# A change to a kernel

A Trainium2 kernel in Tile. Each change is traced through the code before it is run; then its result is given, and at the end why.

## The inputs

From the reference program:

~~~python
kernel_name = 'mk_cond_seq_d4_seqx_r4_36b2bd'
~~~

The reference program's inputs, by name, type and shape:

~~~text
x: float32 [64, 64, 256]
cond_256: float32 [64, 64]
L0_cond_norm_w: float32 [256, 64]
L0_cond_up_w: float32 [2048, 256]
L0_cond_down_w: float32 [256, 1024]
L1_cond_attn_gamma_w: float32 [256, 64]
L1_cond_attn_beta_w: float32 [256, 64]
L1_cond_W_q: float32 [256, 256]
L1_cond_W_k: float32 [256, 256]
L1_cond_W_v: float32 [256, 256]
L1_cond_W_o: float32 [256, 256]
L1_cond_attn_alpha_w: float32 [256, 64]
L1_cond_ffn_gamma_w: float32 [256, 64]
L1_cond_ffn_beta_w: float32 [256, 64]
L1_cond_gate_w: float32 [1024, 256]
L1_cond_hidden_w: float32 [1024, 256]
L1_cond_out_w: float32 [256, 1024]
L1_cond_out_b: float32 [256]
L1_cond_ffn_alpha_w: float32 [256, 64]
L2_cond_weight: float32 [256]
L2_cond_bias: float32 [256]
L2_cond_lin_w: float32 [256, 64]
L2_cond_lin_b: float32 [256]
L3_cond_Wd: float32 [128, 256]
L3_cond_bd: float32 [128]
L3_cond_Wu: float32 [256, 128]
L3_cond_bu: float32 [256]
L3_cond_Wdd: float32 [32768, 64]
L3_cond_bdd: float32 [32768]
L3_cond_Wdu: float32 [32768, 64]
L3_cond_bdu: float32 [32768]
~~~

## The kernel

This version passes the check below.

~~~python
from contextlib import ExitStack
import concourse.bass as bass
import concourse.tile as tile
from concourse import mybir
from concourse.masks import make_identity
from concourse._compat import with_exitstack
F32 = mybir.dt.float32
F32R = mybir.dt.float32r
BF16 = mybir.dt.bfloat16
AF = mybir.ActivationFunctionType
ALU = mybir.AluOpType
AX = mybir.AxisListType
PSUM = bass.MemoryType.PSUM
DRAM = bass.MemoryType.DRAM
P = 128
NB = 64
L = 64
D = 256
NTOK = NB * L
T = 512
NBLK = NTOK // T
BB = T // L
TT = T // P
FF = 1024
BN = 128
X1 = 5
MAGIC = 12582912.0
V_NORM, V_AG, V_AB, V_AA, V_FG, V_FB, V_FA, V_LIN = range(8)
@with_exitstack
def tile_kernel(ctx: ExitStack, tc, xT, x, condT, cw, upT, downT, qkvT, woT, ghT, outT_w,
                vecs, rows, g1, g2, gb, out):
    nc = tc.nc
    const = ctx.enter_context(tc.tile_pool(name="const", bufs=1))
    wts = ctx.enter_context(tc.tile_pool(name="wts", bufs=1))
    main = ctx.enter_context(tc.tile_pool(name="main", bufs=1))
    dram = ctx.enter_context(tc.tile_pool(name="dram", bufs=1, space=DRAM))
    x1d = dram.tile([NTOK, D], F32, name="x1d")
    x2d = dram.tile([NTOK, D], F32, name="x2d")
    alphad = dram.tile([3, NB, D], F32, name="alphad")
    s1d = dram.tile([2, NB, 128, BN], F32, name="s1d")
    s2d = dram.tile([2, NB, 64, D], F32, name="s2d")
    pools = {}
    side = ExitStack()
    pools["kv"] = side.enter_context(tc.tile_pool(name="kv", bufs=1, side="right"))
    phase = ExitStack()
    pools["a"] = phase.enter_context(tc.tile_pool(name="a", bufs=1))
    pools["ps"] = phase.enter_context(tc.tile_pool(name="psa", bufs=1, space=PSUM))
    pools["tags"] = dict(mm=8)
    uid = [0]
    def bank(tag):
        uid[0] += 1
        tags = pools["tags"]
        if tag not in tags:
            tag = "mm"
        return pools["ps"].tile([P, 512], F32, tag=tag, bufs=tags[tag], name=f"{tag}_{uid[0]}")
    def banks(tag, n):
        uid[0] += 1
        return pools["ps"].tile([P, n, 512], F32, tag=tag, bufs=pools["tags"][tag], name=f"{tag}_{uid[0]}")
    def block(name):
        return main.tile([P, TT, D], F32, tag="x1", bufs=X1, name=name)
    def tok(ap, i):
        return ap[i * T:(i + 1) * T, :].rearrange("(t p) d -> p t d", p=P)
    def mm3(out, l, r, first, last):
        nc.tensor.matmul(out, lhsT=l[0], rhs=r[0], start=first, stop=False)
        nc.tensor.matmul(out, lhsT=l[0], rhs=r[1], start=False, stop=False)
        nc.tensor.matmul(out, lhsT=l[1], rhs=r[0], start=False, stop=last)
    def b3(ap):
        return ap.rearrange("p (b l) -> p b l", l=L)
    ordered = ExitStack()
    ordered.enter_context(tc.manual_schedule(engines={mybir.EngineType.PE, mybir.EngineType.Activation, mybir.EngineType.DVE, mybir.EngineType.Pool}))
    ident = const.tile([P, P], F32, name="ident")
    make_identity(nc, ident)
    nhalf = const.tile([P, TT], F32, name="nhalf")
    nc.gpsimd.memset(nhalf, -0.5)
    ct = const.tile([P, NB], F32, name="ct")
    cwn = main.tile([64, D], F32, tag="st", bufs=2, name="cwn")
    nc.sync.dma_start(out=ct[0:64], in_=condT)
    nc.sync.dma_start(out=cwn, in_=cw[:, V_NORM, :])
    nc.sync.dma_start(out=ct[64:128], in_=condT)
    gl = pools["a"].tile([P, NB], F32, name="gl")
    cv = const.tile([P, 8, 2, NB], F32, name="cv")
    vc = const.tile([P, 7, 2], F32, name="vc")
    w2 = const.tile([P, 2], F32, name="w2")
    par = const.tile([P, 2], F32, name="par")
    def bc(v, c, i):
        return cv[:, v, c, i * BB:(i + 1) * BB].unsqueeze(2).broadcast_to([P, BB, L])
    def cond_vector(cwv):
        pb = bank("mm")
        for c in range(2):
            nc.tensor.matmul(pb[:, c * NB:(c + 1) * NB], lhsT=cwv[:, c * P:(c + 1) * P], rhs=ct[0:64],
                             start=True, stop=True)
        return pb[:, 0:2 * NB].rearrange("p (c b) -> p c b", c=2)
    def cond_norm():
        nc.vector.tensor_scalar(cv[:, V_NORM], cond_vector(cwn), 1.0, None, ALU.add)
        nc.vector.tensor_scalar(gl, ct, 0.1, None, ALU.mult)
    crest = {}
    def cond_load():
        nc.sync.dma_start(out=vc, in_=vecs)
        bo = crest["bo"] = main.tile([NB, D], F32, tag="xg", bufs=2, name="bo")
        nc.sync.dma_start(out=bo, in_=rows[0:1, :].broadcast_to([NB, D]))
        for v0 in (1, 5):
            n = min(4, 8 - v0)
            cwt = crest[v0] = main.tile([64, 4, D], F32, tag="x1", bufs=X1, name=f"cwt{v0}")
            nc.sync.dma_start(out=cwt[:, :n], in_=cw[:, v0:v0 + n, :])
    def cond_rest():
        part = const.tile([P, 1], mybir.dt.int32, name="part")
        nc.gpsimd.iota(part, pattern=[[0, 1]], base=0, channel_multiplier=1)
        pbit = const.tile([P, 1], mybir.dt.int32, name="pbit")
        nc.vector.tensor_scalar(pbit, part, 16, None, ALU.bitwise_and)
        pf = const.tile([P, 1], F32, name="pf")
        nc.vector.tensor_copy(pf, pbit)
        nc.vector.tensor_scalar(par[:, 1:2], pf, 1.0 / 16.0, None, ALU.mult)
        nc.vector.tensor_scalar(par[:, 0:1], pf, -1.0 / 16.0, 1.0, ALU.mult, ALU.add)
        nc.vector.tensor_tensor(w2, vc[:, 1, :], vc[:, 1, :], ALU.mult)
        bo = crest["bo"]
        al = main.tile([NB, 3, D], F32, tag="xn", bufs=1, name="al")
        for v0 in (1, 5):
            n = min(4, 8 - v0)
            cwt = crest[v0]
            for v in range(v0, v0 + n):
                src = cond_vector(cwt[:, v - v0])
                if v != V_LIN:
                    nc.vector.tensor_copy(cv[:, v], src)
                    continue
                th = main.tile([P, 2, NB], F32, tag="st", bufs=2, name="th")
                for c in range(2):
                    nc.scalar.activation(th[:, c], src[:, c], AF.Tanh, bias=vc[:, 3, c:c + 1])
                    nc.vector.tensor_scalar(th[:, c], th[:, c], vc[:, 2, c:c + 1], vc[:, 1, c:c + 1],
                                            ALU.add, ALU.mult)
                    nc.vector.tensor_scalar(cv[:, v, c], th[:, c], vc[:, 2, c:c + 1], None, ALU.add)
            for i, v in enumerate((V_AA, V_FA)):
                if v0 <= v < v0 + n:
                    pb = bank("mm")
                    nc.tensor.matmul(pb[:NB, :D], lhsT=ct[0:64], rhs=cwt[:, v - v0], start=True, stop=True)
                    nc.vector.tensor_copy(al[:, i], pb[:NB, :D])
        nc.vector.tensor_tensor(al[:, 2], al[:, 1], bo, ALU.mult)
        nc.gpsimd.dma_start(out=alphad.rearrange("v b d -> b v d"), in_=al)
    class Splitter:
        def __init__(self, *jobs):
            self.todo = [(hi, lo, src.rearrange("(c p) n -> p c n", p=P), c, slice(j, j + step))
                         for hi, lo, src, kc, n, step in jobs for c in range(kc) for j in range(0, n, step)]
            self.there = []
        def load(self):
            if self.todo:
                hi, lo, v, c, js = self.todo.pop(0)
                uid[0] += 1
                st = main.tile([P, 512], F32, tag="st", bufs=2, name=f"st{uid[0]}")[:, :js.stop - js.start]
                nc.sync.dma_start(out=st, in_=v[:, c, js])
                self.there.append((hi[:, c, js], lo[:, c, js], st))
        def turn(self):
            if self.there:
                hi, lo, st = self.there.pop(0)
                nc.scalar.copy(hi, st)
                nc.vector.tensor_tensor(lo, st, hi.bitcast(F32), ALU.subtract)
            self.load()
    def two(pool, name, kc, n):
        return [pool.tile([P, kc, n], F32R, name=f"{name}{k}") for k in range(2)]
    qkv = two(wts, "qkv", 2, 3 * D)
    wo = two(wts, "wo", 2, D)
    def rsqrt(ss, scale, eps, name, n=TT):
        ms = main.tile([P, TT], F32, tag="ms", bufs=2, name=f"ms_{name}")
        nc.gpsimd.tensor_scalar(ms[:, :n], ss, scale, eps, ALU.mult, ALU.add)
        rs = main.tile([P, TT], F32, tag="rs", bufs=2, name=f"rs_{name}")
        nc.gpsimd.tensor_tensor(rs[:, :n], ms[:, :n], nhalf[:, :n], ALU.pow)
        return rs
    def rms(xb, name):
        ss = main.tile([P, TT], F32, tag="ss", bufs=2, name=f"ss{name}")
        for t in range(TT):
            junk = main.tile([P, D], F32, tag="junk", bufs=1, name=f"junk{name}_{t}")
            nc.scalar.activation(junk, xb[:, t], AF.Square, accum_out=ss[:, t:t + 1])
        return rsqrt(ss, 1.0 / D, 1e-6, name)
    def parts(name):
        return [main.tile([P, 2, T], F32R, tag=k, bufs=2, name=f"{k}{name}") for k in ("xh", "xl")]
    def split(hl, c, xs, eng=None):
        nc.scalar.copy(hl[0][:, c], xs)
        (eng or nc.vector).tensor_tensor(hl[1][:, c], xs, hl[0][:, c].bitcast(F32), ALU.subtract)
    def norm_tm(xb, rs, name):
        xn = main.tile([P, TT, D], F32, tag="xn", bufs=1, name=f"xn{name}")
        for t in range(TT):
            nc.vector.tensor_scalar(xn[:, t], xb[:, t], rs[:, t:t + 1], None, ALU.mult)
        return xn, parts(name)
    def norm_turn(xn, hl, i, c, vg, vb):
        pt = bank("mm")
        for t in range(TT):
            nc.tensor.transpose(pt[:, t * P:(t + 1) * P], xn[:, t, c * P:(c + 1) * P], ident)
        uid[0] += 1
        xg = main.tile([P, T], F32, tag="xg", bufs=2, name=f"xg{uid[0]}")
        nc.vector.tensor_tensor(b3(xg), b3(pt), bc(vg, c, i), ALU.mult)
        nc.gpsimd.tensor_tensor(b3(xg), b3(xg), bc(vb, c, i), ALU.add)
        return lambda: split(hl, c, xg, nc.gpsimd)
    def norm_fm(*args):
        norm_turn(*args)()
    def load_rows(which, tag, i):
        at = pools["bc"].tile([P, TT, D], F32, tag=tag, bufs=1, name=f"rows{which}_{i}")
        for h in range(2):
            src = alphad[which, i * BB:(i + 1) * BB, :].rearrange("(t h) d -> h t d", h=2)[h:h + 1]
            nc.sync.dma_start(out=at[h * 64:(h + 1) * 64], in_=src.broadcast_to([64, TT, D]))
        return at
    GC = 512
    gen_left = [(g, sd, k) for g, sd in ((g1, s1d), (g2, s2d)) for k in range(16384 // (2 * GC))]
    gen_loaded, gen_made = [], []
    def gen_load():
        if gen_left:
            g, sd, k = gen_left.pop(0)
            ks = slice(k * 2 * GC, (k + 1) * 2 * GC)
            uid[0] += 1
            gt = pools["a"].tile([P, 2 * GC], F32, tag="gt", bufs=4, name=f"gt{uid[0]}")
            nc.sync.dma_start(out=gt, in_=g[:, ks])
            gen_loaded.append((gt, sd.rearrange("s b x y -> b s (x y)")[:, :, ks]))
    def gen_make():
        if gen_loaded:
            gt, dst = gen_loaded.pop(0)
            pb = [bank("gen") for _ in range(2)]
            for s, c in ((0, 0), (1, 1), (0, 1), (1, 0)):
                h = slice(s * 64, (s + 1) * 64)
                nc.tensor.matmul(pb[s][c * 64:(c + 1) * 64], lhsT=gl[h], rhs=gt[h, c * GC:(c + 1) * GC],
                                 start=True, stop=True, tile_position=(64 * s, 64 * c))
            gen_made.append((pb, dst))
    def gen_store():
        if gen_made:
            pb, dst = gen_made.pop(0)
            uid[0] += 1
            stg = pools["a"].tile([P, 2, GC], F32, tag="stg", bufs=2, name=f"stg{uid[0]}")
            for s in range(2):
                nc.scalar.copy(stg[:, s], pb[s])
            for c in range(2):
                nc.gpsimd.dma_start(out=dst[:, :, c * GC:(c + 1) * GC], in_=stg[c * 64:(c + 1) * 64])
    def l0(hooks):
        pool = pools["a"]
        up = two(pool, "up", 2, 2 * FF)
        wq = pool.tile([P, 8, D], BF16, name="wq")
        sa = const.tile([P, 2], F32, name="sa")
        sb = const.tile([P, 4], F32, name="sb")
        wm = sb[:, 1:2]
        blk, til = {}, {}
        ups = {}
        def load_up(j, queue):
            js = slice(j * 512, (j + 1) * 512)
            ups[j] = main.tile([P, 2, 512], F32, tag="x1", bufs=X1, name=f"upst{j}")
            queue.dma_start(out=ups[j], in_=upT.rearrange("(c p) n -> p c n", p=P)[:, :, js])
        def split_half(j, c):
            js = slice(j * 512, (j + 1) * 512)
            st = ups[j]
            nc.scalar.copy(up[0][:, c, js], st[:, c])
            (nc.vector if c == 0 else nc.gpsimd).tensor_tensor(up[1][:, c, js], st[:, c],
                                                              up[0][:, c, js].bitcast(F32), ALU.subtract)
        def ternary():
            dv = downT.rearrange("(f p) d -> p f d", p=P)
            ones = main.tile([P, P], F32, tag="junk", bufs=1, name="ones")
            nc.gpsimd.memset(ones, 1.0)
            wd = [block(f"wd{j}") for j in range(2)]
            for j in range(2):
                nc.sync.dma_start(out=wd[j], in_=dv[:, 4 * j:4 * j + 4, :])
                wj = main.tile([P, 4, D], F32, tag="xn", bufs=1, name=f"wj{j}")
                nc.scalar.activation(wj, wd[j], AF.Abs, accum_out=sa[:, j:j + 1])
            til["wd"] = wd
            til["ones"] = ones
        def ternary_rest():
            wd, ones = til.pop("wd"), til.pop("ones")
            nc.vector.tensor_tensor(sb[:, 0:1], sa[:, 0:1], sa[:, 1:2], ALU.add)
            pb = bank("mm")
            nc.tensor.matmul(pb[:, 0:1], lhsT=ones, rhs=sb[:, 0:1], start=True, stop=True)
            nc.vector.tensor_scalar(sb[:, 1:2], pb[:, 0:1], 1.0 / (FF * D), 1e-5, ALU.mult, ALU.max)
            nc.vector.reciprocal(sb[:, 2:3], sb[:, 1:2])
            for j in range(2):
                wj = main.tile([P, 4, D], F32, tag="xn", bufs=1, name=f"wk{j}")
                nc.vector.tensor_scalar(wj, wd[j], sb[:, 2:3], MAGIC, ALU.mult, ALU.add)
                nc.vector.tensor_scalar(wj, wj, -MAGIC, 1.0, ALU.add, ALU.min)
                nc.vector.tensor_scalar(wq[:, 4 * j:4 * j + 4, :], wj, -1.0, None, ALU.max)
        def prep_load(i):
            xf = pool.tile([P, 2, T], F32, tag="xf", bufs=1, name=f"xf{i}")
            nc.sync.dma_start(out=xf, in_=xT.rearrange("(c p) t -> p c t", p=P)[:, :, i * T:(i + 1) * T])
            xt = block(f"xt{i}")
            nc.sync.dma_start(out=xt, in_=tok(x, i))
            blk[i] = [xt, xf, parts(f"l0_{i}"), None]
        def prep_part(i, c):
            xf, hl = blk[i][1:3]
            xs = main.tile([P, T], F32, tag="xg", bufs=2, name=f"xs{i}_{c}")
            nc.vector.tensor_tensor(b3(xs), b3(xf[:, c]), bc(V_NORM, c, i), ALU.mult)
            split(hl, c, xs)
        def prep_scale(i):
            blk[i][1] = rms(blk[i][0], f"l0_{i}")
        def upper(n, ch, part=None):
            i, t = divmod(n, TT)
            xt, rs, (xh, xl), _ = blk[i]
            ts = slice(t * P, (t + 1) * P)
            if ch == 0 and part != "rest":
                til[n] = pool.tile([P, FF], F32, tag="h", bufs=2, name=f"h{n}")
            h = til[n]
            if part != "rest":
                til[n, ch] = pg, pv = bank("up"), bank("up")
                for dst, off in ((pg, FF), (pv, 0)):
                    o = slice(off + ch * 512, off + (ch + 1) * 512)
                    for c in range(2):
                        mm3(dst, (xh[:, c, ts], xl[:, c, ts]), (up[0][:, c, o], up[1][:, c, o]), c == 0, c == 1)
            if part == "products":
                return
            pg, pv = til.pop((n, ch))
            g = pool.tile([P, 512], F32, tag="g", bufs=2, name=f"g{n}_{ch}")
            nc.scalar.activation(g, pg, AF.Gelu, scale=rs[:, t:t + 1])
            nc.vector.scalar_tensor_tensor(h[:, ch * 512:(ch + 1) * 512], pv, rs[:, t:t + 1], g,
                                           ALU.mult, ALU.mult)
        def quant(n):
            h = til[n]
            am = pool.tile([P, 4], F32, tag="am", bufs=4, name=f"am{n}")
            nc.vector.tensor_reduce(am[:, 0:1], h, AX.X, ALU.max, apply_absolute_value=True)
            nc.vector.tensor_scalar(am[:, 1:2], am[:, 0:1], 1e-5, 1.0 / 127.0, ALU.max, ALU.mult)
            nc.vector.reciprocal(am[:, 2:3], am[:, 1:2])
            nc.vector.tensor_scalar(h, h, am[:, 2:3], MAGIC, ALU.mult, ALU.add)
            q = pool.tile([P, FF], BF16, tag="q", bufs=2, name=f"q{n}")
            nc.vector.tensor_scalar(q, h, -MAGIC, 127.0, ALU.add, ALU.min)
            qt = pool.tile([P, 8, P], BF16, tag="qt", bufs=3, name=f"qt{n}")
            nc.sync.dma_start_transpose(out=qt, in_=q)
            til[n] = (am, qt)
        def lower(n):
            i, t = divmod(n, TT)
            am, qt = til.pop(n)
            if t == 0:
                blk[i][3] = block(f"x1_{i}")
            xt, x1 = blk[i][0], blk[i][3]
            nc.vector.tensor_scalar(am[:, 3:4], am[:, 1:2], wm, None, ALU.mult)
            py = bank("mm")
            for f in range(8):
                nc.tensor.matmul(py[:, :D], lhsT=qt[:, f, :], rhs=wq[:, f, :], start=f == 0, stop=f == 7)
            nc.vector.scalar_tensor_tensor(x1[:, t], py[:, :D], am[:, 3:4], xt[:, t], ALU.mult, ALU.add)
            if t == TT - 1:
                nc.gpsimd.dma_start(out=tok(x1d, i), in_=x1)
                del blk[i]
        load_up(2, nc.scalar)
        load_up(0, nc.scalar)
        prep_load(0)
        load_up(3, nc.scalar)
        load_up(1, nc.sync)
        nc.scalar.activation(sa, nhalf[:, 0:2], AF.Gelu)
        cond_norm()
        for _ in range(2):
            gen_load()
        split_half(2, 0)
        prep_part(0, 0)
        split_half(2, 1)
        prep_part(0, 1)
        split_half(0, 0)
        split_half(0, 1)
        prep_scale(0)
        upper(0, 0, "products")
        upper(1, 0, "products")
        gen_make()
        gen_make()
        for j in (3, 1):
            for c in range(2):
                split_half(j, c)
        upper(0, 0, "rest")
        upper(1, 0, "rest")
        gen_store()
        ternary()
        gen_store()
        gen_load()
        gen_load()
        N = NBLK * TT
        for n in range(N + 2):
            if n < N:
                if n > 1:
                    upper(n, 0)
                if n % 2 == 0 and n > 0:
                    gen_make()
                    gen_make()
                    gen_load()
                    gen_load()
                    gen_store()
                    gen_store()
                upper(n, 1)
                if n == 0:
                    ternary_rest()
                if n % TT == 0 and n // TT + 1 < NBLK:
                    prep_load(n // TT + 1)
                if n % TT == 1 and n // TT + 1 < NBLK:
                    prep_part(n // TT + 1, 0)
                    prep_part(n // TT + 1, 1)
                if n % TT == 2 and n // TT + 1 < NBLK:
                    prep_scale(n // TT + 1)
                quant(n)
            for hook in hooks.get(n, ()):
                hook()
            if n >= 2:
                lower(n - 2)
    ablk, units = {}, {}
    def a_start(i):
        a_load(i)
        a_begin(i)
        a_scale(i)
    def a_load(i):
        x1 = block(f"ax1_{i}")
        nc.sync.dma_start(out=x1, in_=tok(x1d, i))
        ablk[i] = dict(x1=x1)
    def a_begin(i):
        ablk[i]["rs"] = rms(ablk[i]["x1"], f"a{i}")
    def a_scale(i):
        ablk[i]["n"] = norm_tm(ablk[i]["x1"], ablk[i]["rs"], f"a{i}")
    def a_norm(i, c):
        norm_fm(*ablk[i]["n"], i, c, V_AG, V_AB)
    def a_val(i, tp):
        kv, vx = pools["kv"], pools["vx"]
        xh, xl = ablk[i]["n"][1]
        pv = bank("mm")
        for u in range(2):
            ts = slice((2 * tp + u) * P, (2 * tp + u + 1) * P)
            for c in range(2):
                mm3(pv[:, u * D:(u + 1) * D], (xh[:, c, ts], xl[:, c, ts]),
                    (qkv[0][:, c, 2 * D:], qkv[1][:, c, 2 * D:]), c == 0, c == 1)
        for e in range(2):
            nc.scalar.copy(vx[:, 2 * tp:2 * tp + 2, e, :, e * 16:(e + 1) * 16],
                           pv.rearrange("p (u e h d) -> p u e h d", u=2, e=2, d=16)[:, :, e])
        if tp == 0:
            return
        vb = kv.tile([P, TT, 2, 8, 32], F32, tag="vb", bufs=2, name=f"vb{i}")
        for e in range(2):
            for h in range(2):
                nc.sync.dma_start(out=vb[e * 64:(e + 1) * 64, :, h], in_=vx[h * 64:(h + 1) * 64, :, e])
        ablk[i]["vb"] = vb
        ablk[i]["qf"] = kv.tile([P, 2, T], F32, tag="qf", bufs=2, name=f"qf{i}")
        ablk[i]["kb"] = kv.tile([P, 2, BB, 2, L], F32, tag="kb", bufs=2, name=f"kb{i}")
    def a_qk(i, m, which):
        xh, xl = ablk[i]["n"][1]
        dst = bank("mm")
        o = slice(which * D + m * P, which * D + (m + 1) * P)
        for c in range(2):
            mm3(dst, (qkv[0][:, c, o], qkv[1][:, c, o]), (xh[:, c], xl[:, c]), c == 0, c == 1)
        if which == 0:
            nc.scalar.copy(ablk[i]["qf"][:, m], dst)
        else:
            for e in range(2):
                nc.scalar.activation(ablk[i]["kb"][:, m, :, e, :], b3(dst), AF.Copy, scale=par[:, e:e + 1])
    def a_ahead(i, k):
        [lambda: a_norm(i, 0), lambda: a_norm(i, 1), lambda: a_val(i, 0), lambda: a_val(i, 1),
         lambda: a_qk(i, 0, 1), lambda: a_qk(i, 0, 0), lambda: a_qk(i, 1, 1), lambda: a_qk(i, 1, 0)][k]()
    def a_score(w):
        i, tp = w // 2, w % 2
        pool = pools["b"]
        qf, kb = ablk[i]["qf"], ablk[i]["kb"]
        pS = banks("S", 4)
        for u in range(2):
            for m in range(2):
                for j in range(4):
                    js = slice(32 * j, 32 * (j + 1))
                    for h in range(2):
                        b = 4 * tp + 2 * u + h
                        nc.tensor.matmul(pS[h * 64:(h + 1) * 64, j, (2 * u + m) * P:(2 * u + m + 1) * P],
                                         lhsT=qf[js, m, b * L:(b + 1) * L],
                                         rhs=kb[js, m, b].rearrange("p e l -> p (e l)"),
                                         start=True, stop=True, tile_position=(32 * j, 64 * h))
        units[w] = dict(pS=pS, ex=[], pts=[], mx=pool.tile([P, 2, 32], F32, tag="mx", bufs=2, name=f"mx{w}"))
    def a_shift(w, e):
        pool, U = pools["b"], units[w]
        sv = U["pS"][:, 2 * e:2 * e + 2].rearrange("p j (a l) -> p (j a) l", l=L)
        ms = U["mx"][:, 0, 16 * e:16 * e + 16]
        nc.vector.tensor_reduce(ms, sv, AX.X, ALU.max)
        ex = pool.tile([P, 16, L], F32, tag="ex2", bufs=2, name=f"ex{w}_{e}")
        nc.vector.tensor_tensor(ex, sv, ms.unsqueeze(2).broadcast_to([P, 16, L]), ALU.subtract)
        U["ex"].append(ex)
    def a_exp(w, e):
        ex = units[w]["ex"][e]
        nc.scalar.activation(ex, ex, AF.Exp, scale=0.25)
    def a_sum(w, e):
        pool, U = pools["b"], units[w]
        nc.vector.tensor_reduce(U["mx"][:, 1, 16 * e:16 * e + 16], U["ex"][e], AX.X, ALU.add)
    def a_recip(w):
        pool, U = pools["b"], units[w]
        rz = U["rz"] = pool.tile([P, 4, 4, 2], F32, tag="rz", bufs=2, name=f"rz{w}")
        nc.vector.reciprocal(rz, U["mx"][:, 1].rearrange("p (j a h) -> p a j h", j=4, h=2))
    def a_rows(w):
        rp = units[w]["rp"] = pools["b"].tile([P, 32, 16], F32, tag="rp", bufs=1, name=f"rp{w}")
        nc.scalar.copy(rp, units[w]["rz"].rearrange("p a j h -> p (a j h)").unsqueeze(2).broadcast_to([P, 32, 16]))
    def a_turn(w, e):
        U = units[w]
        pv = U["ex"][e].rearrange("p (b h) l -> p b (h l)", h=2)
        pt = pools["b"].tile([P, 2, 512], F32, tag="pts", bufs=2, name=f"pts{w}_{e}")
        for k in range(2):
            pT = bank("mm")
            for a in range(4):
                nc.tensor.transpose(pT[:, a * P:(a + 1) * P], pv[:, 4 * k + a], ident)
            if w % 2 == 1 and k == 1:
                nc.vector.tensor_copy(pt[:, k], pT)
            else:
                nc.scalar.copy(pt[:, k], pT)
        U["pts"].append(pt)
    def a_weigh(w):
        i, tp = w // 2, w % 2
        pool = pools["b"]
        U = units.pop(w)
        pts, rp = U["pts"], U["rp"]
        po, vb = bank("po"), ablk[i]["vb"]
        for u in range(2):
            for m in range(2):
                for h in range(2):
                    o = (2 * u + m) * P + h * 64
                    for j in range(4):
                        nc.tensor.matmul(po[32 * j:32 * (j + 1), o:o + 64],
                                         lhsT=vb[:, 2 * tp + u, h, 4 * m + j, :], rhs=pts[j // 2][:, j % 2, o:o + 64],
                                         start=True, stop=True, tile_position=(0, 32 * j))
        of = pool.tile([P, 512], F32, tag="of", bufs=1, name=f"of{w}")
        nc.scalar.copy(of, po)
        pr = bank("mm")
        for a in range(4):
            nc.tensor.transpose(pr[:, a * P:(a + 1) * P], rp[:, 8 * a:8 * a + 8].rearrange("p h d -> p (h d)"), ident)
        nc.vector.tensor_tensor(of, of, pr, ALU.mult)
        units[w, "f"] = of
    def a_parts(w):
        pool = pools["b"]
        of = units.pop((w, "f"))
        oh = pool.tile([P, 512], F32R, tag="oh", bufs=3, name=f"oh{w}")
        ol = pool.tile([P, 512], F32R, tag="ol", bufs=3, name=f"ol{w}")
        nc.scalar.copy(oh, of)
        (nc.vector if w == 2 * NBLK - 1 else nc.gpsimd).tensor_tensor(ol, of, oh.bitcast(F32), ALU.subtract)
        units[w, "o"] = (oh, ol)
    def a_project(w):
        i, tp = w // 2, w % 2
        oh, ol = (o.rearrange("p (u c q) -> p u c q", u=2, c=2) for o in units.pop((w, "o")))
        if tp == 0:
            ablk[i]["x2"] = block(f"ax2_{i}")
        x1, at, x2 = ablk[i]["x1"], ablk[i]["at"], ablk[i]["x2"]
        py = bank("mm")
        for u in range(2):
            for c in range(2):
                mm3(py[:, u * D:(u + 1) * D], (oh[:, u, c], ol[:, u, c]), (wo[0][:, c], wo[1][:, c]),
                    c == 0, c == 1)
        dst = x2[:, 2 * tp:2 * tp + 2]
        nc.vector.tensor_tensor(dst, py.rearrange("p (t d) -> p t d", d=D), at[:, 2 * tp:2 * tp + 2], ALU.mult)
        nc.gpsimd.tensor_tensor(dst, dst, x1[:, 2 * tp:2 * tp + 2], ALU.add)
        if tp == 1:
            nc.gpsimd.dma_start(out=tok(x2d, i), in_=x2)
            del ablk[i]
    fblk, fun = {}, {}
    def f_start(i):
        f_load(i)
        f_begin(i)
        f_scale(i)
    def f_load(i):
        x2 = block(f"fx2_{i}")
        nc.sync.dma_start(out=x2, in_=tok(x2d, i))
        fblk[i] = dict(x2=x2)
    def f_begin(i):
        fblk[i]["rs"] = rms(fblk[i]["x2"], f"f{i}")
    def f_scale(i):
        fblk[i]["n"] = norm_tm(fblk[i]["x2"], fblk[i]["rs"], f"f{i}")
    def f_norm(i, c):
        norm_fm(*fblk[i]["n"], i, c, V_FG, V_FB)
    def f_rows(i):
        fblk[i]["at"] = load_rows(1, "alpha", i)
        ab = load_rows(2, "ab", i)
        x2 = fblk[i]["x2"]
        for tp in range(TT // 2):
            s = slice(2 * tp, 2 * tp + 2)
            nc.gpsimd.tensor_tensor(x2[:, s], x2[:, s], ab[:, s], ALU.add)
    def f_products(n):
        i, f = divmod(n, 8)
        gh = pools["gh"]
        xh, xl = fblk[i]["n"][1]
        pg, pv = bank("gh"), bank("gh")
        for dst, off in ((pg, 0), (pv, FF)):
            o = slice(off + f * P, off + (f + 1) * P)
            for c in range(2):
                mm3(dst, (gh[0][:, c, o], gh[1][:, c, o]), (xh[:, c], xl[:, c]), c == 0, c == 1)
        return pg, pv
    def f_inner(n):
        pg, pv = f_products(n)
        sg = main.tile([P, T], F32, tag="st", bufs=2, name=f"sg{n}")
        nc.scalar.activation(sg, pg, AF.Silu)
        nc.vector.tensor_tensor(sg, pv, sg, ALU.mult)
        return sg
    def f_keep(n):
        pg, pv = f_products(n)
        nc.scalar.copy(room[n][:, 0], pg)
        nc.vector.tensor_copy(room[n][:, 1], pv)
    def f_kept(n):
        g, v = room[n][:, 0], room[n][:, 1]
        nc.scalar.activation(g, g, AF.Silu)
        nc.vector.tensor_tensor(g, v, g, ALU.mult)
        return g
    def f_parts(n, sg):
        pool = pools["b"]
        h_hi = pool.tile([P, T], F32R, tag="oh", bufs=3, name=f"hhi{n}")
        h_lo = pool.tile([P, T], F32R, tag="ol", bufs=3, name=f"hlo{n}")
        nc.scalar.copy(h_hi, sg)
        nc.vector.tensor_tensor(h_lo, sg, h_hi.bitcast(F32), ALU.subtract)
        fun[n] = (h_hi, h_lo)
    def f_outer(n):
        i, f = divmod(n, 8)
        h_hi, h_lo = fun.pop(n)
        wout = pools["wout"]
        if f == 0:
            fblk[i]["acc"] = [bank("acc") for _ in range(2)]
        acc = fblk[i]["acc"]
        for t in range(TT):
            ts = slice(t * P, (t + 1) * P)
            mm3(acc[t // 2][:, (t % 2) * D:(t % 2 + 1) * D], (h_hi[:, ts], h_lo[:, ts]),
                (wout[0][:, f], wout[1][:, f]), f == 0 and t % 2 == 0, f == 7 and t % 2 == 1)
    def f_residual(i):
        pool = pools["c"]
        B = fblk[i]
        x2, at = B["x2"], B["at"]
        x3 = block(f"x3_{i}")
        st = pool.tile([P, TT, 6], F32, tag="bst", bufs=2, name=f"bst{i}")
        mv = pool.tile([P, TT, 2], F32, tag="bmv", bufs=2, name=f"bmv{i}")
        for tp in range(TT // 2):
            s = slice(2 * tp, 2 * tp + 2)
            nc.vector.tensor_tensor(x3[:, s], B["acc"][tp].rearrange("p (t d) -> p t d", d=D), at[:, s], ALU.mult)
        for tp in range(TT // 2):
            s = slice(2 * tp, 2 * tp + 2)
            nc.vector.tensor_tensor(x3[:, s], x3[:, s], x2[:, s], ALU.add)
            for t in (2 * tp, 2 * tp + 1):
                nc.vector.bn_stats(st[:, t], x3[:, t])
                nc.vector.bn_aggr(mv[:, t], st[:, t])
        rs = rsqrt(mv[:, :, 1], 1.0, 1e-5, f"ln{i}")
        for t in range(TT):
            nc.vector.tensor_scalar(x3[:, t], x3[:, t], mv[:, t, 0:1], rs[:, t:t + 1], ALU.subtract, ALU.mult)
        fblk[i] = dict(x3=x3)
    def f_weights(i):
        pool = pools["c"]
        fblk[i]["wd"], fblk[i]["wu"] = [], []
        for k in range(2):
            bs = slice(i * BB + 4 * k, i * BB + 4 * k + 4)
            wd = pool.tile([P, 4, 2, BN], F32, tag="wd", bufs=4, name=f"wd{i}_{k}")
            for c in range(2):
                nc.sync.dma_start(out=wd[:, :, c, :], in_=s1d[c, bs].rearrange("b d n -> d b n"))
            wu = pool.tile([P, 4, D], F32, tag="wu", bufs=4, name=f"wu{i}_{k}")
            for s in range(2):
                nc.sync.dma_start(out=wu[s * 64:(s + 1) * 64], in_=s2d[s, bs].rearrange("b n d -> n b d"))
            bias = pools["bias"]
            for w, row in ((wd.rearrange("p b c n -> p b (c n)"), bias[:, 0]), (wu, bias[:, 1])):
                nc.gpsimd.tensor_tensor(w, w, row.unsqueeze(1).broadcast_to([P, 4, D]), ALU.add)
            fblk[i]["wd"].append(wd)
            fblk[i]["wu"].append(wu)
    def f_adapt(i, c):
        B = fblk[i]
        if c == 0:
            B["x4"] = pools["c"].tile([P, 2, T], F32, tag="x4", bufs=2, name=f"x4_{i}")
        pt = bank("mm")
        for t in range(TT):
            nc.tensor.transpose(pt[:, t * P:(t + 1) * P], B["x3"][:, t, c * P:(c + 1) * P], ident)
        nc.vector.scalar_tensor_tensor(b3(B["x4"][:, c]), b3(pt), w2[:, c:c + 1], bc(V_LIN, c, i),
                                       ALU.mult, ALU.add)
    def f_down(i):
        B = fblk[i]
        pd = bank("mm")
        for b in range(BB):
            bl = slice(b * L, (b + 1) * L)
            for c in range(2):
                for s in range(2):
                    nc.tensor.matmul(pd[s * 64:(s + 1) * 64, bl], lhsT=B["wd"][b // 4][:, b % 4, c, s * 64:(s + 1) * 64],
                                     rhs=B["x4"][:, c, bl], start=c == 0, stop=c == 1, tile_position=(0, 64 * s))
        B["dn"] = pools["c"].tile([P, T], F32, tag="dn", bufs=1, name=f"dn{i}")
        nc.scalar.activation(B["dn"], pd, AF.Relu, bias=vc[:, 5, 0:1])
    def f_up(i):
        B = fblk.pop(i)
        yo = pools["c"].tile([P, 2, T], F32, tag="yo", bufs=1, name=f"yo{i}")
        for c in range(2):
            pu = bank("mm")
            for b in range(BB):
                bl = slice(b * L, (b + 1) * L)
                for s in range(2):
                    o = c * P + s * 64
                    nc.tensor.matmul(pu[s * 64:(s + 1) * 64, bl], lhsT=B["wu"][b // 4][:, b % 4, o:o + 64],
                                     rhs=B["dn"][:, bl], start=True, stop=True, tile_position=(0, 64 * s))
            nc.vector.scalar_tensor_tensor(yo[:, c], pu, vc[:, 4, c:c + 1], B["x4"][:, c], ALU.add, ALU.add)
            nc.sync.dma_start(out=out[c * P:(c + 1) * P, i * T:(i + 1) * T], in_=yo[:, c])
    def f_last(i):
        pool = pools["c"]
        B = fblk.pop(i)
        x2, at = B["x2"], B["at"]
        x3 = block(f"x3_{i}")
        H = T // 2
        st = pool.tile([P, TT, 6], F32, tag="bst", bufs=2, name=f"bst{i}")
        mv = pool.tile([P, TT, 2], F32, tag="bmv", bufs=2, name=f"bmv{i}")
        x4 = pool.tile([P, 2, T], F32, tag="x4", bufs=2, name=f"x4_{i}")
        rss = []
        for k in range(2):
            s = slice(2 * k, 2 * k + 2)
            nc.vector.tensor_tensor(x3[:, s], B["acc"][k].rearrange("p (t d) -> p t d", d=D), at[:, s], ALU.mult)
            nc.vector.tensor_tensor(x3[:, s], x3[:, s], x2[:, s], ALU.add)
            for t in (2 * k, 2 * k + 1):
                nc.vector.bn_stats(st[:, t], x3[:, t])
                nc.vector.bn_aggr(mv[:, t], st[:, t])
            rss.append(rsqrt(mv[:, s, 1], 1.0, 1e-5, f"ln{i}_{k}", 2))
        f_down(i - 1)
        f_up(i - 1)
        dn = pool.tile([P, T], F32, tag="dn", bufs=1, name=f"dn{i}")
        yo = pool.tile([P, 2, T], F32, tag="yo", bufs=1, name=f"yo{i}")
        for k in range(2):
            hs = slice(k * H, (k + 1) * H)
            for u in range(2):
                t = 2 * k + u
                nc.vector.tensor_scalar(x3[:, t], x3[:, t], mv[:, t, 0:1], rss[k][:, u:u + 1], ALU.subtract, ALU.mult)
            pt = bank("gh")
            for c in range(2):
                for u in range(2):
                    nc.tensor.transpose(pt[:, c * H + u * P:c * H + (u + 1) * P],
                                        x3[:, 2 * k + u, c * P:(c + 1) * P], ident)
            for c in range(2):
                nc.vector.scalar_tensor_tensor(
                    b3(x4[:, c, hs]), b3(pt[:, c * H:(c + 1) * H]), w2[:, c:c + 1],
                    cv[:, V_LIN, c, i * BB + 4 * k:i * BB + 4 * k + 4].unsqueeze(2).broadcast_to([P, 4, L]),
                    ALU.mult, ALU.add)
        for k in range(2):
            hs = slice(k * H, (k + 1) * H)
            pd = bank("mm")
            for b in range(4):
                bl = slice((4 * k + b) * L, (4 * k + b + 1) * L)
                for c in range(2):
                    for s in range(2):
                        nc.tensor.matmul(pd[s * 64:(s + 1) * 64, b * L:(b + 1) * L],
                                         lhsT=B["wd"][k][:, b, c, s * 64:(s + 1) * 64], rhs=x4[:, c, bl],
                                         start=c == 0, stop=c == 1, tile_position=(0, 64 * s))
            nc.scalar.activation(dn[:, hs], pd[:, :H], AF.Relu, bias=vc[:, 5, 0:1])
            pu = bank("gh")
            for b in range(4):
                bl = slice((4 * k + b) * L, (4 * k + b + 1) * L)
                for c in range(2):
                    for s in range(2):
                        o = c * P + s * 64
                        nc.tensor.matmul(pu[s * 64:(s + 1) * 64, c * H + b * L:c * H + (b + 1) * L],
                                         lhsT=B["wu"][k][:, b, o:o + 64], rhs=dn[:, bl],
                                         start=True, stop=True, tile_position=(0, 64 * s))
            for c in range(2):
                nc.vector.scalar_tensor_tensor(yo[:, c, hs], pu[:, c * H:(c + 1) * H], vc[:, 4, c:c + 1],
                                               x4[:, c, hs], ALU.add, ALU.add)
                nc.sync.dma_start(out=out[c * P:(c + 1) * P, i * T + k * H:i * T + (k + 1) * H], in_=yo[:, c, hs])
    vx = pools["vx"] = pools["kv"].tile([P, TT, 2, 8, 32], F32, name="vx")
    nc.gpsimd.memset(vx, 0.0)
    splits = Splitter((qkv[0], qkv[1], qkvT, 2, 3 * D, 256), (wo[0], wo[1], woT, 2, D, 256))
    hooks = {3: [cond_load], 4: [cond_rest], 7: [splits.load]}
    for n in range(8, 16):
        hooks[n] = [splits.turn]
    last = NBLK * TT
    hooks[last - 7] = [lambda: a_load(0)]
    hooks[last - 6] = [lambda: a_begin(0)]
    hooks[last - 5] = [lambda: a_scale(0), lambda: a_load(1)]
    hooks[last - 4] = [lambda: a_norm(0, 0), lambda: a_begin(1)]
    hooks[last - 3] = [lambda: a_norm(0, 1)]
    hooks[last - 2] = [lambda: a_scale(1)]
    hooks[last - 1] = [lambda: a_load(2), lambda: a_ahead(0, 2), lambda: a_ahead(0, 3), lambda: a_ahead(0, 4)]
    hooks[last] = [lambda: a_begin(2), lambda: a_norm(1, 0), lambda: a_ahead(0, 5), lambda: a_norm(1, 1), lambda: a_ahead(0, 6), lambda: a_scale(2), lambda: a_ahead(0, 7)]
    l0(hooks)
    phase.close()
    fw = ctx.enter_context(tc.tile_pool(name="fw", bufs=1, reuse_waits="tile"))
    pools["b"] = pools["bc"] = ctx.enter_context(tc.tile_pool(name="b", bufs=1, reuse_waits="tile"))
    phase = ExitStack()
    pools["ps"] = phase.enter_context(tc.tile_pool(name="psb", bufs=1, space=PSUM, reuse_waits="tile"))
    pools["tags"] = dict(S=1, mm=4)
    pools["gh"] = two(fw, "gh", 2, 2 * FF)
    pools["wout"] = two(fw, "wout", 8, D)
    splits = Splitter((*pools["gh"], ghT, 2, 2 * FF, 512), (*pools["wout"], outT_w, 8, D, 256))
    splits.load()
    N = NBLK * 8
    W = 2 * NBLK
    def rooms():
        kv = pools["kv"]
        k0 = kv.tile([P, 2, 2, T], F32, tag="kb", bufs=2, name="keep0")
        k1 = kv.tile([P, 2, T], F32, tag="qf", bufs=2, name="keep1")
        return [k0[:, 0], k0[:, 1], k1]
    def a_norm_turn(i, c):
        if i < NBLK:
            return norm_turn(*ablk[i]["n"], i, c, V_AG, V_AB)
        return norm_turn(*fblk[0]["n"], 0, c, V_FG, V_FB)
    late = []
    for w in range(W):
        i, tp = divmod(w, 2)
        todo = [lambda k=k: a_ahead(i + 1, k) for k in ((2, 3, 4) if tp == 0 else (5, 6, 7))]
        if i + 1 == NBLK:
            if tp == 0:
                room = rooms()
            todo = [lambda: f_keep(0), lambda: f_keep(1)] if tp == 0 else [lambda: f_keep(2), lambda: a_turn(w, 0)]
            todo.append(lambda: None)
        a_score(w)
        a_shift(w, 0)
        if w > 0:
            a_weigh(w - 1)
        a_shift(w, 1)
        if tp == 1:
            ablk[i]["at"] = load_rows(0, "alpha", i)
            if i + 3 < NBLK:
                a_load(i + 3)
            elif i + 3 == NBLK:
                f_load(0)
        if tp == 0 and w > 0:
            if i + 2 < NBLK:
                a_scale(i + 2)
            elif i + 2 == NBLK:
                f_scale(0)
        a_exp(w, 0)
        if w > 0:
            a_parts(w - 1)
        todo[0]()
        a_sum(w, 0)
        todo[1]()
        a_exp(w, 1)
        todo[2]()
        for rest in late:
            rest()
        late = []
        if tp == 0 and i + 2 <= NBLK:
            late = [a_norm_turn(i + 2, c) for c in range(2)]
        a_sum(w, 1)
        if w > 0:
            a_project(w - 1)
        a_recip(w)
        if 1 <= w < 14:
            splits.turn()
            if w % 4 == 0:
                splits.turn()
        if w < W - 1:
            a_turn(w, 0)
            a_turn(w, 1)
            a_rows(w)
        if tp == 1:
            if i + 3 < NBLK:
                a_begin(i + 3)
            elif i + 3 == NBLK:
                f_begin(0)
    phase.close()
    pools["ps"] = ctx.enter_context(tc.tile_pool(name="psc", bufs=1, space=PSUM, reuse_waits="tile"))
    pools["tags"] = dict(gh=4, mm=2, acc=2)
    a_turn(W - 1, 1)
    a_rows(W - 1)
    s0 = f_kept(0)
    f_parts(0, s0)
    s1 = f_kept(1)
    f_parts(1, s1)
    s3 = f_inner(3)
    a_weigh(W - 1)
    s2 = f_kept(2)
    a_parts(W - 1)
    f_outer(0)
    f_outer(1)
    f_parts(2, s2)
    f_parts(3, s3)
    a_project(W - 1)
    f_rows(0)
    f_start(1)
    s4 = f_inner(4)
    f_outer(2)
    f_parts(4, s4)
    f_outer(3)
    ordered.close()
    side.close()
    pools["c"] = ctx.enter_context(tc.tile_pool(name="c", bufs=1, side="right", reuse_waits="tile"))
    bias = pools["bias"] = pools["c"].tile([P, 2, D], F32, name="bias")
    gbt = main.tile([P, 4, D], F32, tag="xn", bufs=1, name="gbt")
    nc.sync.dma_start(out=gbt, in_=gb)
    for k in range(2):
        nc.vector.scalar_tensor_tensor(bias[:, k], gbt[:, 2 * k + 1], 0.1, gbt[:, 2 * k], ALU.mult, ALU.add)
    for n in range(5, N + 2):
        i, f = divmod(n, 8)
        if n < N:
            f_parts(n, f_inner(n))
        if n == N:
            f_weights(NBLK - 1)
        if n > 5:
            f_outer(n - 2)
        if f == 1 and 0 < i < NBLK:
            f_residual(i - 1)
            f_weights(i - 1)
        if i == NBLK:
            continue
        if f == 3:
            f_rows(i)
            if i + 1 < NBLK:
                f_start(i + 1)
        if i + 1 < NBLK and f in (5, 6):
            f_norm(i + 1, f - 5)
        if i > 0:
            if f in (4, 5):
                f_adapt(i - 1, f - 4)
            if f == 6 and i + 1 < NBLK:
                f_down(i - 1)
            if f == 7 and i + 1 < NBLK:
                f_up(i - 1)
    f_last(NBLK - 1)
def kernel(x, cond_256, L0_cond_norm_w, L0_cond_up_w, L0_cond_down_w, L1_cond_attn_gamma_w,
           L1_cond_attn_beta_w, L1_cond_W_q, L1_cond_W_k, L1_cond_W_v, L1_cond_W_o,
           L1_cond_attn_alpha_w, L1_cond_ffn_gamma_w, L1_cond_ffn_beta_w, L1_cond_gate_w,
           L1_cond_hidden_w, L1_cond_out_w, L1_cond_out_b, L1_cond_ffn_alpha_w, L2_cond_weight,
           L2_cond_bias, L2_cond_lin_w, L2_cond_lin_b, L3_cond_Wd, L3_cond_bd, L3_cond_Wu,
           L3_cond_bu, L3_cond_Wdd, L3_cond_bdd, L3_cond_Wdu, L3_cond_bdu):
    import numpy as np
    import concourse.bacc as bacc
    from concourse.bass_utils import run_bass_kernel_spmd
    def col(v):
        v = np.asarray(v)
        if v.shape[0] == P:
            return np.stack([v, v], axis=1)
        return v.reshape(2, P).T
    xa = np.asarray(x).reshape(NTOK, D)
    cws = [L0_cond_norm_w, L1_cond_attn_gamma_w, L1_cond_attn_beta_w, L1_cond_attn_alpha_w,
           L1_cond_ffn_gamma_w, L1_cond_ffn_beta_w, L1_cond_ffn_alpha_w, L2_cond_lin_w]
    wv = np.asarray(L1_cond_W_v).reshape(8, 2, 16, D).transpose(1, 0, 2, 3).reshape(D, D)
    qkvT = np.concatenate([np.asarray(L1_cond_W_q).T, np.asarray(L1_cond_W_k).T, wv.T], axis=1)
    ghT = np.concatenate([np.asarray(L1_cond_gate_w).T, np.asarray(L1_cond_hidden_w).T], axis=1)
    vecs = np.stack([col(v) for v in (L1_cond_out_b, L2_cond_weight, L2_cond_bias, L2_cond_lin_b,
                                      L3_cond_bu, L3_cond_bd, L3_cond_bu)], axis=1)
    def gmat(w, n0, n1):
        wt = np.asarray(w).reshape(n0, n1, 64).transpose(2, 1, 0).reshape(64, 2, n0 * n1 // 2)
        return wt.transpose(1, 0, 2).reshape(P, n0 * n1 // 2)
    down = [np.asarray(b).reshape(BN, 2, P).transpose(2, 1, 0).reshape(P, D) for b in (L3_cond_Wd, L3_cond_bdd)]
    upw = [np.asarray(b).reshape(D, BN).T for b in (L3_cond_Wu, L3_cond_bdu)]
    arrays = {
        "xT": xa.T, "x": xa, "condT": np.asarray(cond_256).T,
        "cw": np.stack([np.asarray(w).T for w in cws], axis=1),
        "upT": np.asarray(L0_cond_up_w).T, "downT": np.asarray(L0_cond_down_w).T,
        "qkvT": qkvT, "woT": np.asarray(L1_cond_W_o).T, "ghT": ghT,
        "outT_w": np.asarray(L1_cond_out_w).T, "vecs": vecs,
        "rows": np.asarray(L1_cond_out_b).reshape(1, D),
        "g1": gmat(L3_cond_Wdd, BN, D), "g2": gmat(L3_cond_Wdu, D, BN),
        "gb": np.stack(down + upw, axis=1),
    }
    arrays = {k: np.ascontiguousarray(v) for k, v in arrays.items()}
    nc = bacc.Bacc("TRN2", target_bir_lowering=False, num_devices=1)
    args = {k: nc.dram_tensor(f"in_{k}", v.shape, mybir.dt.from_np(v.dtype), kind="ExternalInput").ap()
            for k, v in arrays.items()}
    args["out"] = nc.dram_tensor("out_y", (D, NTOK), F32, kind="ExternalOutput").ap()
    with tile.TileContext(nc) as tc:
        tile_kernel(tc, **args)
    r = run_bass_kernel_spmd(nc, [{f"in_{k}": v for k, v in arrays.items()}], core_ids=[0])
    got = r.results[0]["out_y"]
    return np.ascontiguousarray(np.asarray(got).T.reshape(NB, L, D))
~~~

## The check

Each version is built for the chip and then run in the instruction-level simulator with its race detector on. The run must end, and the outputs must be finite and agree with the reference within bounds. A version can fail by a data race, a semaphore race, a deadlock, NaN or inf, wrong values, a read of memory that it has not written, or a refusal by the build. The simulator fills memory that was never written with NaN and refuses most reads of bytes that still belong to an earlier tile. Tile gives a tile its slot at its first write; tiles of one tag take their slots in the order in which the code first writes them, while other ready work may be reordered; a deadlock over slots is found when the kernel is built.

## Change 1, to the kernel above

~~~diff
--- before.py
+++ after.py
@@ -76,7 +76,6 @@
     cwn = main.tile([64, D], F32, tag="st", bufs=2, name="cwn")
     nc.sync.dma_start(out=ct[0:64], in_=condT)
     nc.sync.dma_start(out=cwn, in_=cw[:, V_NORM, :])
-    nc.sync.dma_start(out=ct[64:128], in_=condT)
     gl = pools["a"].tile([P, NB], F32, name="gl")
     cv = const.tile([P, 8, 2, NB], F32, name="cv")
     vc = const.tile([P, 7, 2], F32, name="vc")
@@ -92,6 +91,8 @@
         return pb[:, 0:2 * NB].rearrange("p (c b) -> p c b", c=2)
     def cond_norm():
         nc.vector.tensor_scalar(cv[:, V_NORM], cond_vector(cwn), 1.0, None, ALU.add)
+    def gen_begin():
+        nc.sync.dma_start(out=ct[64:128], in_=condT)
         nc.vector.tensor_scalar(gl, ct, 0.1, None, ALU.mult)
     crest = {}
     def cond_load():
@@ -244,17 +245,16 @@
             nc.scalar.copy(up[0][:, c, js], st[:, c])
             (nc.vector if c == 0 else nc.gpsimd).tensor_tensor(up[1][:, c, js], st[:, c],
                                                               up[0][:, c, js].bitcast(F32), ALU.subtract)
+        def ternary_load():
+            til["wd"] = [block(f"wd{j}") for j in range(2)]
+            til["ones"] = main.tile([P, P], F32, tag="xg", bufs=2, name="ones")
+            nc.gpsimd.memset(til["ones"], 1.0)
+            for j in range(2):
+                nc.sync.dma_start(out=til["wd"][j], in_=downT.rearrange("(f p) d -> p f d", p=P)[:, 4 * j:4 * j + 4, :])
         def ternary():
-            dv = downT.rearrange("(f p) d -> p f d", p=P)
-            ones = main.tile([P, P], F32, tag="junk", bufs=1, name="ones")
-            nc.gpsimd.memset(ones, 1.0)
-            wd = [block(f"wd{j}") for j in range(2)]
             for j in range(2):
-                nc.sync.dma_start(out=wd[j], in_=dv[:, 4 * j:4 * j + 4, :])
                 wj = main.tile([P, 4, D], F32, tag="xn", bufs=1, name=f"wj{j}")
-                nc.scalar.activation(wj, wd[j], AF.Abs, accum_out=sa[:, j:j + 1])
-            til["wd"] = wd
-            til["ones"] = ones
+                nc.scalar.activation(wj, til["wd"][j], AF.Abs, accum_out=sa[:, j:j + 1])
         def ternary_rest():
             wd, ones = til.pop("wd"), til.pop("ones")
             nc.vector.tensor_tensor(sb[:, 0:1], sa[:, 0:1], sa[:, 1:2], ALU.add)
@@ -273,11 +273,16 @@
             xt = block(f"xt{i}")
             nc.sync.dma_start(out=xt, in_=tok(x, i))
             blk[i] = [xt, xf, parts(f"l0_{i}"), None]
-        def prep_part(i, c):
+        def prep_parts(i):
             xf, hl = blk[i][1:3]
-            xs = main.tile([P, T], F32, tag="xg", bufs=2, name=f"xs{i}_{c}")
-            nc.vector.tensor_tensor(b3(xs), b3(xf[:, c]), bc(V_NORM, c, i), ALU.mult)
-            split(hl, c, xs)
+            xss = []
+            for c in range(2):
+                xs = main.tile([P, T], F32, tag="xg", bufs=2, name=f"xs{i}_{c}")
+                nc.vector.tensor_tensor(b3(xs), b3(xf[:, c]), bc(V_NORM, c, i), ALU.mult)
+                xss.append(xs)
+            for c in range(2):
+                split(hl, c, xss[c])
+                yield
         def prep_scale(i):
             blk[i][1] = rms(blk[i][0], f"l0_{i}")
         def upper(n, ch, part=None):
@@ -329,17 +334,16 @@
         load_up(2, nc.scalar)
         load_up(0, nc.scalar)
         prep_load(0)
-        load_up(3, nc.scalar)
+        for _ in range(2):
+            gen_load()
+        load_up(3, nc.sync)
         load_up(1, nc.sync)
         nc.scalar.activation(sa, nhalf[:, 0:2], AF.Gelu)
         cond_norm()
-        for _ in range(2):
-            gen_load()
+        gen_begin()
         split_half(2, 0)
-        prep_part(0, 0)
-        split_half(2, 1)
-        prep_part(0, 1)
-        split_half(0, 0)
+        for c, _ in enumerate(prep_parts(0)):
+            split_half((2, 0)[c], 1 - c)
         split_half(0, 1)
         prep_scale(0)
         upper(0, 0, "products")
@@ -352,7 +356,6 @@
         upper(0, 0, "rest")
         upper(1, 0, "rest")
         gen_store()
-        ternary()
         gen_store()
         gen_load()
         gen_load()
@@ -370,18 +373,24 @@
                     gen_store()
                 upper(n, 1)
                 if n == 0:
+                    ternary_load()
+                if n == 1:
+                    ternary()
+                if n == 2:
                     ternary_rest()
                 if n % TT == 0 and n // TT + 1 < NBLK:
                     prep_load(n // TT + 1)
                 if n % TT == 1 and n // TT + 1 < NBLK:
-                    prep_part(n // TT + 1, 0)
-                    prep_part(n // TT + 1, 1)
+                    for _ in prep_parts(n // TT + 1):
+                        pass
                 if n % TT == 2 and n // TT + 1 < NBLK:
                     prep_scale(n // TT + 1)
                 quant(n)
             for hook in hooks.get(n, ()):
                 hook()
-            if n >= 2:
+            if n == 3:
+                lower(0)
+            if n >= 3:
                 lower(n - 2)
     ablk, units = {}, {}
     def a_start(i):
~~~

### Trace

1. The hunks in order.
 - `ct[64:128]` DMA and the `gl` multiply move into a new `gen_begin()`, called right after `cond_norm()`; both buffers are unchanged.
 - `ternary()` is divided: `ternary_load()` allocates `wd0`, `wd1` (tag `x1`, 5 slots) and `ones`, which changes from tag `junk` (1 slot) to tag `xg` (`bufs=2`). `ternary()` keeps the two Abs activations (`xn`, 1 slot).
 - `prep_part(i, c)` becomes the generator `prep_parts(i)`: it writes both `xs{i}_0` and `xs{i}_1` (tag `xg`) before either `split`.
 - The start sequence: `gen_load` twice before `load_up(3)`, which moves to the sync queue; the `split_half` calls run between yields.
 - `ternary()` leaves the prologue. `ternary_load` runs at n=0, `ternary` at n=1, `ternary_rest` at n=2.
 - `prep_parts(n // TT + 1)` is drained at n%4==1. `lower(0)` moves from n=2 to n=3.

2. `gen_begin`. The multiply reads all 128 partitions of `ct`; rows 0:64 come from the earlier DMA and rows 64:128 from the DMA one line above. Both writes precede the read in code, so Tile's dependency tracking gives the waits. `gl` is first read by `gen_make()`, later. Closed by `nc.sync.dma_start(out=ct[64:128], in_=condT)` standing before the multiply.

3. Start loads and tag `x1`. First writes run upst2, upst0, xt0, upst3, upst1: five tiles in five slots. `gt` has 4 slots and two loads are issued early, with two more after the stores. Nothing waits on a missing slot here.

4. The split order in the prologue. `enumerate(prep_parts(0))`: the first `next` writes xs0_0 and xs0_1 on VectorE, then runs `split(hl, 0, ...)` and yields; the body calls `split_half(2, 1)`. The second `next` splits c=1 and the body calls `split_half(0, 0)`. With `split_half(2, 0)` before and `split_half(0, 1)` after, pieces 2 and 0 are complete before `upper(0, 0, "products")`, which reads columns 1024:1536 and 0:512. xs0_0 takes `xg` slot 0 and xs0_1 slot 1, both empty at that time. Complete.

5. Tag `xg` at n=0. `ternary_load()` writes `ones` by `nc.gpsimd.memset(til["ones"], 1.0)`. It is the third `xg` tile, so it needs one of xs0_0 or xs0_1 released. Both were read for the last time by their `split` in the prologue, on ScalarE and VectorE, so the memset can run. From here `ones` holds one of the two slots. Its last reader is the matmul `lhsT=ones` in `ternary_rest()`, now at n=2.

6. Tag `xg` at n=1. `n % TT == 1` holds and `n // TT + 1` is 1, below `NBLK` = 8, so `prep_parts(1)` runs. Does it find two slots?
 - xs1_0 takes the slot that `ones` does not hold.
 - xs1_1 is written by the second `nc.vector.tensor_tensor(b3(xs), ...)`, before any `split`. It needs either xs1_0's slot or that of `ones`.
 - xs1_0 is freed only after `split(hl, 0, xss[0])`, whose subtraction runs on `nc.vector` because no `eng` is passed. In code this subtraction comes after the write of xs1_1.
 - `ones` is freed only after the matmul in `ternary_rest()` at n=2. That matmul reads `sb[:, 0:1]`, written by `nc.vector.tensor_tensor(sb[:, 0:1], ...)`, which is also behind the write of xs1_1 on VectorE.

7. Could VectorE run either of those first? `tc.manual_schedule(engines={... DVE, Pool})` encloses `l0` and closes much later at `ordered.close()`, so VectorE keeps the code's order. The Trainium skill says VectorE's queue is strict FIFO as well. Could `ones` be placed after xs1_1? Tiles of one tag are first written in the code's order, and `ones` precedes both xs1 tiles. Both releases thus depend on instructions behind the waiting one: a cycle over slots.

8. Was that cycle present before? Formerly `prep_part` split xs1_0 before writing xs1_1, and `ones` was under `junk`, so two `xg` slots were enough. With the new pair form alone, two slots would also do; with `ones` alone, one slot would serve the alternating form. The two alterations together require three slots at n=1 and two exist.

9. Remaining places. `wd0` and `wd1` take the slots of upst2 and upst0, already split. xt1 takes upst3's. At n=3 `cond_load` runs before `lower(0)`: cwt1 takes upst1's slot, cwt5 a slot freed by `ternary_rest`, and x1_0 the other. xt2 at n=4 waits for `cond_rest` to free a cwt, with no return path. This part holds together.

10. `lower(0)` at n=3: quant(3) writes qt3, the fourth `qt` tile in 3 slots, whose DMA transpose waits for the reads of qt0 in `lower(0)`. Those matmuls need qt0 and `wq`, finished at n=2, and do not depend on qt3. `am` has 4 slots for am0..am3. Then `lower(1)` follows, and n=4 does `lower(2)`; every index is used once, and `til.pop(n)` finds its key.

11. `sa` is written by the Gelu warm-up, then by the Abs activations at n=1, and read at n=2; `wq` is written at n=2 before its first use at n=3. No unwritten read appears.

12. Weighing: the only fault is the `xg` slot cycle at n=1, and it holds on every schedule that keeps VectorE's order. It requires no timing and would be met when slots are assigned at the build. The forecast is a deadlock over slots.

Verdict before the run: it deadlocks (chance of passing: 3 in 100).

### Result

The version deadlocked.

~~~text
DeadlockException: Deadlock detected!
Tile xf2_540 (needed by I-541, InstDMACopy from kernel.py::272) is waiting for a slot of tag 'xf' of pool 'a' (bufs=1); all of that tag's slots are held by xf1_256.
Tile cwt5_454 (needed by I-455, InstDMACopy from kernel.py::105) is waiting for a slot of tag 'x1' of pool 'main' (bufs=5); all of that tag's slots are held by cwt1_452, wd0_250, wd1_251, xt0_115, xt1_258.
Tile xs1_1_294 (needed by I-295, InstTensorTensor from kernel.py::281) is waiting for a slot of tag 'xg' of pool 'main' (bufs=2); all of that tag's slots are held by ones_252, xs1_0_292.
Tile gt72_712 (needed by I-713, InstDMACopy from kernel.py::209) is waiting for a slot of tag 'gt' of pool 'a' (bufs=4); all of that tag's slots are held by gt26_339, gt27_341, gt45_509, gt46_511.
If the tiles on a line above must be live at the same time, raise bufs= for their tag or give some of them another tag.
  line 929, in kernel: with tile.TileContext(nc) as tc:
~~~

## Trying a fix

Step 6 found it: the message's `xs1_1_294` waits for tag `xg` (bufs=2), held by `ones_252` and `xs1_0_292`. The retagging of `ones` set it off; `ones` needs a slot outside `xg`, and `junk` is unused between `prep_scale(0)` and `prep_scale(1)`.

~~~diff
--- before.py
+++ after.py
@@ -248,5 +248,5 @@
         def ternary_load():
             til["wd"] = [block(f"wd{j}") for j in range(2)]
-            til["ones"] = main.tile([P, P], F32, tag="xg", bufs=2, name="ones")
+            til["ones"] = main.tile([P, P], F32, tag="junk", bufs=1, name="ones")
             nc.gpsimd.memset(til["ones"], 1.0)
             for j in range(2):
~~~

Both `xg` slots are free for the pair at n=1. In `junk`, `ones` follows `prep_scale(0)`, and its matmul in `ternary_rest()` at n=2 precedes `prep_scale(1)`, so one slot suffices. It adds no space: `junk` already holds [P, D]. The other waits listed follow from the stopped VectorE. The remaining risk is the full `x1` tag at n=3 and n=4, where `wd0`, `wd1` and then the `cwt` tiles free slots in time. Chance of passing: 92 in 100.

The patched version passed the check.

The pass confirms that `ones` in `junk` clears the cycle and that the check finds no second fault; the patched version was not run on a chip. The patch gives up only the retagging of `ones`, so the `Square` of `prep_scale(1)` waits again for `ones`. Three slots of `xg` at all its sites would count enough for the pair and `ones`, but the 2,048 more bytes a partition do not fit: the pools open in the attention phase already take 211,968 of about 208 KiB; that was not run.

## Why change 1 failed

A tile takes its slot at its first write, as the check states, and keeps it until its last reader, as the holders in the message show. A new tile's write cannot wait for a release that stands behind it on an engine kept in the code's order; `manual_schedule` keeps DVE so. Before the change `ones` had tag `junk`, and each xs was split before the next was written.

On a chip. The build stops while the instructions are being ordered, so no program exists and nothing reaches a chip.

The trace in hindsight. The forecast was right. Step 6 decided it, by placing both releases behind the waiting write, and step 7 closed the way out.

The pass bears out step 8 where it says that two slots serve the pair form alone; its claim about `ones` with the alternating form was not run. Step 9's account of `x1` agrees with the pass too: that tag needed no change, so its line in the message was a consequence. The trace did not foresee the lines for xf2 and gt72, which add no cause of their own.

To carry over. When a change gives a long-lived tile a tag with few slots, or writes several tiles of that tag before reading any, count the tiles live at once. Where they exceed the slots, check that the release which the next first write waits for does not itself depend on that write, for example through data or through an engine's fixed order.
